# A change to a kernel

A Trainium2 kernel in raw Bass. Each change is traced through the code before it is run; then its result is given, and at the end why.

## The kernel

This version passes the check below.

~~~python
import concourse.bass as bass
from concourse import mybir
from contextlib import ExitStack
F32 = mybir.dt.float32
I32 = mybir.dt.int32
U32 = mybir.dt.uint32
ALU = mybir.AluOpType
ACT = mybir.ActivationFunctionType
def build_tower(nc, dense_ctx, ids, tables, W_top1, b_top1, W_top2, b_top2, W_top3, out):
    P = 128
    B, NF = ids.shape
    D = tables[0].shape[1]
    ND = dense_ctx.shape[1]
    NPAIR = NF * (NF - 1) // 2
    NZ, H1 = W_top1.shape
    H2 = W_top2.shape[1]
    assert D == P and B % P == 0 and NZ == NPAIR + ND and NF <= 32
    NT = B // P
    SLOTS = 2
    FP = 32
    SG = P // FP
    NG = P // SG
    TPB = 512 // P
    FGROUPS = [(f, min(TPB, NF - f)) for f in range(0, NF, TPB)]
    MGROUPS = [(m, min(TPB, NF - m)) for m in range(1, NF, TPB)]
    NFG, NMG = len(FGROUPS), len(MGROUPS)
    GPB = TPB
    NGB = NG // GPB
    KZ = [(k, min(P, NZ - k)) for k in range(0, NZ, P)]
    C1, C2 = H1 // P, H2 // P
    NB_ROWS = 2 * C2 + C1
    HC1 = C1 // 2
    assert HC1 == 2 and C2 == 2 and NT % SLOTS == 0 and NGB % 2 == 0
    with ExitStack() as ctx:
        def sb(name, shape, dt=F32):
            return ctx.enter_context(nc.sbuf_tensor(name, shape, dt))
        def psum(name, shape):
            return ctx.enter_context(nc.psum_tensor(name, shape, F32))
        def sem(name):
            return ctx.enter_context(nc.semaphore(name))
        idx = sb("idx", [P, NT, NF], I32)
        rows = sb("rows", [P, SLOTS, NF, D])
        cols = sb("cols", [P, SLOTS, P, FP])
        gram = sb("gram", [P, SLOTS, NF, NG])
        z = sb("z", [NG, SLOTS, SG, NZ])
        zT = sb("zT", [P, len(KZ), P])
        h1T = sb("h1T", [P, C1, P])
        h2T = sb("h2T", [P, C2, P])
        y = sb("y", [1, NT, NG, SG])
        w1 = sb("w1", [P, len(KZ), H1])
        w2 = sb("w2", [P, C1, H2])
        small_rows = sb("small_rows", [NB_ROWS, P])
        small = sb("small", [P, NB_ROWS])
        ident = sb("ident", [P, P])
        ps_cols = [psum(f"ps_cols{i}", [P, TPB, P]) for i in range(2)]
        ps_gram = [psum(f"ps_gram{i}", [P, GPB, P]) for i in range(2)]
        ps_pick = [psum(f"ps_pick{i}", [P, TPB, P]) for i in range(2)]
        ps_z = psum("ps_z", [P, 4, P])
        ps_h = psum("ps_h", [P, 4, P])
        bank_of = [ps_h, ps_z]
        ids_in = sem("ids_in")
        w1_in = sem("w1_in")
        w2_in = sem("w2_in")
        small_in = sem("small_in")
        dense_in = [sem(f"dense_in{s}") for s in range(SLOTS)]
        ident_zero = sem("ident_zero")
        ident_ready = sem("ident_ready")
        pad_ready = sem("pad_ready")
        rows_in = [[sem(f"rows_in{s}_{k}") for k in range(NFG)] for s in range(SLOTS)]
        small_turned = sem("small_turned")
        small_ready = sem("small_ready")
        rows_turned = sem("rows_turned")
        cols_ready = [sem("cols_ready_dve"), sem("cols_ready_act")]
        gram_made = sem("gram_made")
        gram_ready = [sem("gram_ready_dve"), sem("gram_ready_act")]
        gram_turned = sem("gram_turned")
        z_ready = [sem("z_ready_dve"), sem("z_ready_act")]
        z_turned = sem("z_turned")
        zT_ready = sem("zT_ready")
        h1_made = sem("h1_made")
        h1_ready = [sem("h1_ready_dve"), sem("h1_ready_act")]
        h2_made = sem("h2_made")
        h2_ready = [sem("h2_ready_dve"), sem("h2_ready_act")]
        y_made = sem("y_made")
        y_ready = sem("y_ready")
        out_done = sem("out_done")
        w3_col = C1 + C2
        block = ctx.enter_context(nc.Block())
        @block.sync
        def _(sp):
            sp.dma_start(idx[:], ids.rearrange("(t p) f -> p t f", p=P)).then_inc(ids_in, 16)
            sp.dma_start(small_rows[0:C1, :], b_top1.rearrange("(c p) -> c p", p=P)).then_inc(small_in, 16)
            sp.dma_start(small_rows[C1:C1 + C2, :], b_top2.rearrange("(c p) -> c p", p=P)).then_inc(small_in, 16)
            sp.dma_start(small_rows[w3_col:w3_col + C2, :],
                         W_top3.rearrange("(c p) one -> c (p one)", p=P)).then_inc(small_in, 16)
            nfull = NZ // P
            sp.dma_start(w1[:, 0:nfull, :],
                         W_top1[0:nfull * P, :].rearrange("(k p) o -> p k o", p=P)).then_inc(w1_in, 16)
            sp.dma_start(w1[0:NZ - nfull * P, nfull, :], W_top1[nfull * P:NZ, :]).then_inc(w1_in, 16)
            sp.dma_start(w2[:], W_top2.rearrange("(k p) o -> p k o", p=P)).then_inc(w2_in, 16)
            dense = dense_ctx.rearrange("(t g s) d -> t g s d", t=NT, s=SG)
            for t in range(NT):
                if t >= SLOTS:
                    sp.wait_ge(z_turned, t - SLOTS + 1)
                sp.dma_start(z[:, t % SLOTS, :, NPAIR:NZ], dense[t]).then_inc(dense_in[t % SLOTS], 16)
            sp.wait_ge(y_ready, NT)
            sp.dma_start(out.rearrange("b one -> one b"), y[:].rearrange("p t g s -> p (t g s)")).then_inc(out_done, 16)
            sp.wait_ge(out_done, 16)
        @block.gpsimd
        def _(pool):
            nc.gpsimd.memset(ident[:], 0.0).then_inc(ident_zero, 1)
            pool.wait_ge(ident_zero, 1)
            nc.gpsimd.affine_select(out=ident[:], in_=ident[:], compare_op=ALU.not_equal, fill=1.0, base=0,
                                    pattern=[[-1, P]], channel_multiplier=1).then_inc(ident_ready, 1)
            pool.wait_ge(ids_in, 16)
            for t in range(NT):
                for k, (f0, nf) in enumerate(FGROUPS):
                    if t >= SLOTS:
                        pool.wait_ge(rows_turned, NFG * (t - SLOTS) + k + 1)
                    for f in range(f0, f0 + nf):
                        nc.gpsimd.indirect_dma_start(
                            out=rows[:, t % SLOTS, f, :], out_offset=None, in_=tables[f],
                            in_offset=bass.IndirectOffsetOnAxis(ap=idx[:, t, f:f + 1].bitcast(U32), axis=0),
                        ).then_inc(rows_in[t % SLOTS][k], 16)
        @block.tensor
        def _(pe):
            pe.wait_ge(ident_ready, 1)
            pe.wait_ge(small_in, 48)
            nc.tensor.transpose(ps_z[:, 0, 0:NB_ROWS], small_rows[:, :],
                                ident[0:NB_ROWS, 0:NB_ROWS]).then_inc(small_turned, 1)
            pe.wait_ge(small_ready, 1)
            pe.wait_ge(pad_ready, 1)
            pe.wait_ge(w1_in, 32)
            pe.wait_ge(w2_in, 16)
            for pair in range(NT // SLOTS):
                for slot in range(SLOTS):
                    t = pair * SLOTS + slot
                    for k, (f0, nf) in enumerate(FGROUPS):
                        q = slot * NFG + k
                        pe.wait_ge(rows_in[slot][k], pair * (16 * nf) + 16 * nf)
                        pe.wait_ge(cols_ready[q % 2], pair * NFG + q // 2)
                        for j in range(nf):
                            last = nc.tensor.transpose(ps_cols[q % 2][:, j, :], rows[:, slot, f0 + j, :], ident[:])
                        last.then_inc(rows_turned, 1)
                    for e in range(2):
                        done = [q for q in range((slot + 1) * NFG) if q % 2 == e]
                        pe.wait_ge(cols_ready[e], pair * NFG + len(done))
                    for gb in range(NGB):
                        pe.wait_ge(gram_ready[gb % 2], t * (NGB // 2) + gb // 2)
                        for j in range(GPB):
                            s0 = (gb * GPB + j) * SG
                            group = cols[:, slot, s0:s0 + SG, :]
                            last = nc.tensor.matmul(
                                ps_gram[gb % 2][:, j, 0:SG * NF].rearrange("p (s m) -> p s m", s=SG),
                                group.rearrange("p s f -> p (s f)"), group[:, :, 0:NF], start=True, stop=True)
                        last.then_inc(gram_made, 1)
                    for e in range(2):
                        pe.wait_ge(gram_ready[e], t * (NGB // 2) + NGB // 2)
                    for k, (m0, nm) in enumerate(MGROUPS):
                        q = slot * NMG + k
                        pe.wait_ge(z_ready[q % 2], pair * NMG + q // 2)
                        for j in range(nm):
                            last = nc.tensor.transpose(ps_pick[q % 2][0:NG, j, :], gram[:, slot, m0 + j, :], ident[:])
                        last.then_inc(gram_turned, 1)
                    for e in range(2):
                        done = [q for q in range((slot + 1) * NMG) if q % 2 == e]
                        pe.wait_ge(z_ready[e], pair * NMG + len(done))
                    pe.wait_ge(dense_in[slot], pair * 16 + 16)
                    pe.wait_ge(y_ready, t)
                    for k, (k0, nk) in enumerate(KZ):
                        for s in range(SG):
                            last = nc.tensor.transpose(ps_z[0:nk, k, s * NG:(s + 1) * NG],
                                                       z[:, slot, s, k0:k0 + nk], ident[0:NG, 0:NG])
                    last.then_inc(z_turned, 1)
                    pe.wait_ge(zT_ready, t * 1 + 1)
                    for c in range(C1):
                        for k, (k0, nk) in enumerate(KZ):
                            last = nc.tensor.matmul(bank_of[c // HC1][:, c % HC1, :], w1[0:nk, k, c * P:(c + 1) * P], zT[0:nk, k, :],
                                                    start=(k == 0), stop=(k == len(KZ) - 1))
                        if c % HC1 == HC1 - 1:
                            last.then_inc(h1_made, 1)
                    for e in range(2):
                        pe.wait_ge(h1_ready[e], t + 1)
                    for c in range(C2):
                        for k in range(C1):
                            last = nc.tensor.matmul(bank_of[c][:, HC1, :], w2[:, k, c * P:(c + 1) * P], h1T[:, k, :],
                                                    start=(k == 0), stop=(k == C1 - 1))
                        last.then_inc(h2_made, 1)
                    for e in range(2):
                        pe.wait_ge(h2_ready[e], t + 1)
                    for k in range(C2):
                        last = nc.tensor.matmul(ps_z[0:1, 3, :], small[:, w3_col + k:w3_col + k + 1], h2T[:, k, :],
                                                start=(k == 0), stop=(k == C2 - 1))
                    last.then_inc(y_made, 1)
        def copies(eng, e, copy, relu, pair, slot):
            t = pair * SLOTS + slot
            for k, (f0, nf) in enumerate(FGROUPS):
                q = slot * NFG + k
                if q % 2 == e:
                    eng.wait_ge(rows_turned, pair * (SLOTS * NFG) + q + 1)
                    copy(cols[:, slot, :, f0:f0 + nf].rearrange("p b f -> p f b"),
                         ps_cols[e][:, 0:nf, :]).then_inc(cols_ready[e], 1)
            for gb in range(e, NGB, 2):
                eng.wait_ge(gram_made, t * NGB + gb + 1)
                for s in range(SG):
                    quad = slice(s * FP, (s + 1) * FP)
                    last = copy(gram[quad, slot, :, gb * GPB:(gb + 1) * GPB].rearrange("p m g -> p g m"),
                                ps_gram[e][quad, :, s * NF:(s + 1) * NF])
                last.then_inc(gram_ready[e], 1)
            for k, (m0, nm) in enumerate(MGROUPS):
                q = slot * NMG + k
                if q % 2 == e:
                    eng.wait_ge(gram_turned, pair * (SLOTS * NMG) + q + 1)
                    for j in range(nm):
                        m = m0 + j
                        last = copy(z[:, slot, :, m * (m - 1) // 2:m * (m + 1) // 2],
                                    ps_pick[e][0:NG, j, :].rearrange("p (s n) -> p s n", s=SG)[:, :, 0:m])
                    last.then_inc(z_ready[e], 1)
            if e == 0:
                eng.wait_ge(z_turned, t + 1)
                copy(zT[:, 0:NZ // P, :], ps_z[:, 0:NZ // P, :])
                copy(zT[0:NZ % P, NZ // P, :], ps_z[0:NZ % P, NZ // P, :]).then_inc(zT_ready, 1)
            eng.wait_ge(h1_made, t * 2 + e + 1)
            for j in range(HC1):
                c = e * HC1 + j
                last = relu(h1T[:, c, :], bank_of[e][:, j, :], small[:, c:c + 1])
            last.then_inc(h1_ready[e], 1)
            eng.wait_ge(h2_made, t * 2 + e + 1)
            relu(h2T[:, e, :], bank_of[e][:, HC1, :], small[:, C1 + e:C1 + e + 1]).then_inc(h2_ready[e], 1)
        @block.vector
        def _(dve):
            nc.vector.memset(cols[:, :, :, NF:FP], 0.0).then_inc(pad_ready, 1)
            dve.wait_ge(small_turned, 1)
            nc.vector.tensor_copy(small[:], ps_z[:, 0, 0:NB_ROWS]).then_inc(small_ready, 1)
            dve.wait_ge(small_ready, 1)
            def relu(o, i, bias):
                return nc.vector.tensor_scalar(o, i, bias, 0.0, ALU.add, ALU.max)
            with dve.Fori(0, NT // SLOTS) as pair:
                for slot in range(SLOTS):
                    copies(dve, 0, nc.vector.tensor_copy, relu, pair, slot)
        @block.scalar
        def _(act):
            act.wait_ge(small_ready, 1)
            def relu(o, i, bias):
                return nc.scalar.activation(o, i, ACT.Relu, bias=bias)
            with act.Fori(0, NT // SLOTS) as pair:
                for slot in range(SLOTS):
                    t = pair * SLOTS + slot
                    copies(act, 1, nc.scalar.copy, relu, pair, slot)
                    act.wait_ge(y_made, t + 1)
                    nc.scalar.copy(y[:, bass.ds(t, 1), :, :].rearrange("p t g s -> p (t s) g"),
                                   ps_z[0:1, 3, :].rearrange("p (s g) -> p s g", s=SG)).then_inc(y_ready, 1)
N_TABLES = 27
INPUTS = (["dense_ctx", "ids"] + [f"tbl_{i}" for i in range(N_TABLES)]
          + ["W_top1", "b_top1", "W_top2", "b_top2", "W_top3"])
def kernel(**inputs):
    import numpy as np
    import concourse.bacc as bacc
    from concourse.bass_utils import run_bass_kernel_spmd
    nc = bacc.Bacc("TRN2", target_bir_lowering=False, num_devices=1)
    arrays, args = {}, {}
    for name in INPUTS:
        a = np.ascontiguousarray(inputs[name])
        arrays[f"in_{name}"] = a
        args[name] = nc.dram_tensor(f"in_{name}", a.shape, mybir.dt.from_np(a.dtype), kind="ExternalInput").ap()
    out = nc.dram_tensor("out_y", (arrays["in_ids"].shape[0], 1), F32, kind="ExternalOutput").ap()
    build_tower(nc, args["dense_ctx"], args["ids"], [args[f"tbl_{i}"] for i in range(N_TABLES)],
                args["W_top1"], args["b_top1"], args["W_top2"], args["b_top2"], args["W_top3"], out)
    r = run_bass_kernel_spmd(nc, [arrays], core_ids=[0])
    return r.results[0]["out_y"]
~~~

## The check

Each version is built for the chip and then run in the instruction-level simulator with its race detector on. The run must end, and the outputs must be finite and agree with the reference within bounds. A version can fail by a data race, a semaphore race, a deadlock, NaN or inf, wrong values, a read of memory that it has not written, or a refusal by the build. The simulator fills memory that was never written with NaN and refuses most reads of bytes that still belong to an earlier tile. The race detector takes semaphore waits and drains, with what follows from them, as order. Queue order serves between TensorE's matmuls and transposes, except in the row-tile case below; on another engine it does not order a compute instruction's write after an earlier compute instruction's read, whatever the distance. It also counts as data races, when nothing orders them, two engines on one PSUM bank and 32-partition quadrant, reads included; two matmuls from different row tiles of one tiling mode into one bank and quadrant; and two Pool instructions in which different Q7 cores both read or both write the same 16 partitions, the cores being counted from each operand's start partition. A wait on an engine's compute instruction covers its earlier compute instructions. Most reads of SBUF or PSUM bytes last written under another tensor's name are refused, padding included.

## Change 1, to the kernel above

~~~diff
--- before.py
+++ after.py
@@ -6,6 +6,17 @@
 U32 = mybir.dt.uint32
 ALU = mybir.AluOpType
 ACT = mybir.ActivationFunctionType
+def arithmetic_runs(features, longest):
+    runs, i = [], 0
+    while i < len(features):
+        n, step = 1, 1
+        if i + 1 < len(features):
+            step = features[i + 1] - features[i]
+            while n < longest and i + n < len(features) and features[i + n] - features[i + n - 1] == step:
+                n += 1
+        runs.append((features[i], step, n))
+        i += n
+    return runs
 def build_tower(nc, dense_ctx, ids, tables, W_top1, b_top1, W_top2, b_top2, W_top3, out):
     P = 128
     B, NF = ids.shape
@@ -14,23 +25,84 @@
     NPAIR = NF * (NF - 1) // 2
     NZ, H1 = W_top1.shape
     H2 = W_top2.shape[1]
-    assert D == P and B % P == 0 and NZ == NPAIR + ND and NF <= 32
     NT = B // P
+    PAIR = 2
+    NPR = NT // PAIR
     SLOTS = 2
     FP = 32
     SG = P // FP
     NG = P // SG
     TPB = 512 // P
-    FGROUPS = [(f, min(TPB, NF - f)) for f in range(0, NF, TPB)]
-    MGROUPS = [(m, min(TPB, NF - m)) for m in range(1, NF, TPB)]
-    NFG, NMG = len(FGROUPS), len(MGROUPS)
-    GPB = TPB
-    NGB = NG // GPB
     KZ = [(k, min(P, NZ - k)) for k in range(0, NZ, P)]
+    LASTK = len(KZ) - 1
     C1, C2 = H1 // P, H2 // P
+    HC1 = C1 // 2
     NB_ROWS = 2 * C2 + C1
-    HC1 = C1 // 2
-    assert HC1 == 2 and C2 == 2 and NT % SLOTS == 0 and NGB % 2 == 0
+    w3_col = C1 + C2
+    assert D == P and B == NT * P and NT % PAIR == 0 and NZ == NPAIR + ND and NF <= FP
+    assert HC1 == 2 and C2 == 2
+    ONE_HOT = [13, 14, 15, 16, 22]
+    TP = 125
+    RPP = [tables[f].shape[0] // TP for f in ONE_HOT]
+    assert all(tables[f].shape[0] == TP * r for f, r in zip(ONE_HOT, RPP))
+    MAXR = max(RPP)
+    GATHERED = [f for f in range(NF) if f not in ONE_HOT]
+    LAST_PARTS = [(1, 16), (16, 24), (24, NF)]
+    PARTS = [[(1, NF)]] * (NT - 1) + [LAST_PARTS]
+    RUNS = [r for m0, m1 in [(0, 16), (16, 24), (24, NF)]
+            for r in arithmetic_runs([f for f in GATHERED if m0 <= f < m1], TPB)]
+    NR = len(RUNS)
+    def runs_below(m):
+        return sum(f0 < m for f0, _, _ in RUNS)
+    def groups_per_bank(part):
+        return min(512 // (SG * (part[1] - part[0])), NG // 2)
+    ORDER = []
+    def tile_stages(t, between):
+        made, stages = 0, []
+        for part in PARTS[t]:
+            need = runs_below(part[1])
+            while made < need:
+                stages.append(("turn", t, made))
+                made += 1
+            stages.append(("products", t, part))
+            stages.append(("pick", t, part))
+            if part[1] == NF and part[0] == 1:
+                stages += [("pairs", t, (0, LASTK + 1)), ("layer1", t, (0, LASTK + 1))]
+            elif part[1] == 24:
+                stages += [("pairs", t, (0, LASTK)), ("layer1", t, (0, LASTK))]
+            elif part[1] == NF:
+                stages += [("pairs", t, (LASTK, LASTK + 1)), ("layer1", t, (LASTK, LASTK + 1))]
+        stages.append(("rest", t, None))
+        for at, stage in sorted(between, key=lambda x: x[0], reverse=True):
+            stages.insert(at, stage)
+        return stages
+    def one_hots(pair, which):
+        return [("one_hot", pair, i) for i in which]
+    assert NPR == 2
+    ORDER += one_hots(0, [0, 1])
+    ORDER += tile_stages(0, [(1, s) for s in one_hots(0, [2])] + [(2, s) for s in one_hots(0, [3])]
+                         + [(3, s) for s in one_hots(0, [4])])
+    ORDER += tile_stages(1, [(0, s) for s in one_hots(1, [0])] + [(4, s) for s in one_hots(1, [1])])
+    ORDER += tile_stages(2, [(0, s) for s in one_hots(1, [2])] + [(2, s) for s in one_hots(1, [3])]
+                         + [(4, s) for s in one_hots(1, [4])])
+    ORDER += tile_stages(3, [])
+    turn_no = {(t, k): t * NR + k for t in range(NT) for k in range(NR)}
+    hot_no, work_no, work_end, pairs_no = {}, {}, {}, {}
+    n_work = 0
+    for stage in ORDER:
+        kind, t, what = stage
+        if kind == "one_hot":
+            hot_no[t, what] = len(hot_no)
+        if kind in ("products", "pick"):
+            uses = (NG // groups_per_bank(what) if kind == "products"
+                    else -(-(what[1] - what[0]) // TPB))
+            work_no[stage] = n_work
+            n_work += uses
+            work_end[stage] = n_work
+        if kind == "pairs":
+            pairs_no[stage] = len(pairs_no)
+    def uses_of(e, n):
+        return (n + 1 - e) // 2
     with ExitStack() as ctx:
         def sb(name, shape, dt=F32):
             return ctx.enter_context(nc.sbuf_tensor(name, shape, dt))
@@ -40,8 +112,8 @@
             return ctx.enter_context(nc.semaphore(name))
         idx = sb("idx", [P, NT, NF], I32)
         rows = sb("rows", [P, SLOTS, NF, D])
-        cols = sb("cols", [P, SLOTS, P, FP])
-        gram = sb("gram", [P, SLOTS, NF, NG])
+        cols = sb("cols", [P, NT, P, FP])
+        gram = sb("gram", [P, NF, NG])
         z = sb("z", [NG, SLOTS, SG, NZ])
         zT = sb("zT", [P, len(KZ), P])
         h1T = sb("h1T", [P, C1, P])
@@ -52,29 +124,40 @@
         small_rows = sb("small_rows", [NB_ROWS, P])
         small = sb("small", [P, NB_ROWS])
         ident = sb("ident", [P, P])
+        table = [sb(f"table{i}", [TP, RPP[i], D]) for i in range(len(ONE_HOT))]
+        row_no_int = sb("row_no_int", [P, 2, MAXR], I32)
+        row_no = {r: sb(f"row_no{r}", [P, r]) for r in sorted(set(RPP))}
+        wide_ids = sb("wide_ids", [P, 2, PAIR, P])
+        one_hot = sb("one_hot", [TP, 2, MAXR, PAIR * P])
         ps_cols = [psum(f"ps_cols{i}", [P, TPB, P]) for i in range(2)]
-        ps_gram = [psum(f"ps_gram{i}", [P, GPB, P]) for i in range(2)]
-        ps_pick = [psum(f"ps_pick{i}", [P, TPB, P]) for i in range(2)]
-        ps_z = psum("ps_z", [P, 4, P])
-        ps_h = psum("ps_h", [P, 4, P])
-        bank_of = [ps_h, ps_z]
+        ps_work = [psum(f"ps_work{i}", [P, 512]) for i in range(2)]
+        ps_z = psum("ps_z", [P, TPB, P])
+        ps_ids = psum("ps_ids", [P, PAIR, P])
+        ps_tower = [psum("ps_tower0", [P, TPB, P]), psum("ps_tower1", [P, TPB, P])]
+        ps_hot = ps_tower[1]
         ids_in = sem("ids_in")
         w1_in = sem("w1_in")
         w2_in = sem("w2_in")
         small_in = sem("small_in")
+        table_in = [sem(f"table_in{i}") for i in range(len(ONE_HOT))]
         dense_in = [sem(f"dense_in{s}") for s in range(SLOTS)]
         ident_zero = sem("ident_zero")
         ident_ready = sem("ident_ready")
+        row_no_made = sem("row_no_made")
+        row_no_ready = sem("row_no_ready")
         pad_ready = sem("pad_ready")
-        rows_in = [[sem(f"rows_in{s}_{k}") for k in range(NFG)] for s in range(SLOTS)]
+        rows_in = [[sem(f"rows_in{s}_{k}") for k in range(NR)] for s in range(SLOTS)]
         small_turned = sem("small_turned")
         small_ready = sem("small_ready")
+        wide_ready = sem("wide_ready")
+        ids_turned = sem("ids_turned")
+        hot_ready = sem("hot_ready")
+        hot_made = sem("hot_made")
+        hot_cols = sem("hot_cols")
         rows_turned = sem("rows_turned")
         cols_ready = [sem("cols_ready_dve"), sem("cols_ready_act")]
-        gram_made = sem("gram_made")
-        gram_ready = [sem("gram_ready_dve"), sem("gram_ready_act")]
-        gram_turned = sem("gram_turned")
-        z_ready = [sem("z_ready_dve"), sem("z_ready_act")]
+        work_made = sem("work_made")
+        work_out = [sem("work_out_dve"), sem("work_out_act")]
         z_turned = sem("z_turned")
         zT_ready = sem("zT_ready")
         h1_made = sem("h1_made")
@@ -84,15 +167,24 @@
         y_made = sem("y_made")
         y_ready = sem("y_ready")
         out_done = sem("out_done")
-        w3_col = C1 + C2
+        hot_base = [sum(RPP[:i]) for i in range(len(RPP))]
+        def hots_before(pair, i):
+            return sum(RPP[j] for (q, j), n in hot_no.items() if n < hot_no[pair, i])
         block = ctx.enter_context(nc.Block())
         @block.sync
         def _(sp):
             sp.dma_start(idx[:], ids.rearrange("(t p) f -> p t f", p=P)).then_inc(ids_in, 16)
-            sp.dma_start(small_rows[0:C1, :], b_top1.rearrange("(c p) -> c p", p=P)).then_inc(small_in, 16)
-            sp.dma_start(small_rows[C1:C1 + C2, :], b_top2.rearrange("(c p) -> c p", p=P)).then_inc(small_in, 16)
-            sp.dma_start(small_rows[w3_col:w3_col + C2, :],
-                         W_top3.rearrange("(c p) one -> c (p one)", p=P)).then_inc(small_in, 16)
+            wide = TP // 16 * 16
+            for i, f in enumerate(ONE_HOT):
+                whole = tables[f].rearrange("(p r) d -> p r d", p=TP)
+                sp.dma_start(table[i][0:wide], whole[0:wide]).then_inc(table_in[i], 16)
+                sp.dma_start(table[i][wide:TP], whole[wide:TP]).then_inc(table_in[i], 16)
+                if i == 0:
+                    sp.dma_start(small_rows[0:C1, :], b_top1.rearrange("(c p) -> c p", p=P)).then_inc(small_in, 16)
+                    sp.dma_start(small_rows[C1:C1 + C2, :],
+                                 b_top2.rearrange("(c p) -> c p", p=P)).then_inc(small_in, 16)
+                    sp.dma_start(small_rows[w3_col:w3_col + C2, :],
+                                 W_top3.rearrange("(c p) one -> c (p one)", p=P)).then_inc(small_in, 16)
             nfull = NZ // P
             sp.dma_start(w1[:, 0:nfull, :],
                          W_top1[0:nfull * P, :].rearrange("(k p) o -> p k o", p=P)).then_inc(w1_in, 16)
@@ -104,152 +196,258 @@
                     sp.wait_ge(z_turned, t - SLOTS + 1)
                 sp.dma_start(z[:, t % SLOTS, :, NPAIR:NZ], dense[t]).then_inc(dense_in[t % SLOTS], 16)
             sp.wait_ge(y_ready, NT)
-            sp.dma_start(out.rearrange("b one -> one b"), y[:].rearrange("p t g s -> p (t g s)")).then_inc(out_done, 16)
+            sp.dma_start(out.rearrange("b one -> one b"),
+                         y[:].rearrange("p t g s -> p (t g s)")).then_inc(out_done, 16)
             sp.wait_ge(out_done, 16)
         @block.gpsimd
         def _(pool):
             nc.gpsimd.memset(ident[:], 0.0).then_inc(ident_zero, 1)
+            for n, r in enumerate(row_no):
+                nc.gpsimd.iota(row_no_int[:, n, 0:r], pattern=[[1, r]], base=0,
+                               channel_multiplier=r).then_inc(row_no_made, 1)
             pool.wait_ge(ident_zero, 1)
             nc.gpsimd.affine_select(out=ident[:], in_=ident[:], compare_op=ALU.not_equal, fill=1.0, base=0,
                                     pattern=[[-1, P]], channel_multiplier=1).then_inc(ident_ready, 1)
             pool.wait_ge(ids_in, 16)
             for t in range(NT):
-                for k, (f0, nf) in enumerate(FGROUPS):
+                for k, (f0, step, n) in enumerate(RUNS):
                     if t >= SLOTS:
-                        pool.wait_ge(rows_turned, NFG * (t - SLOTS) + k + 1)
-                    for f in range(f0, f0 + nf):
+                        pool.wait_ge(rows_turned, turn_no[t - SLOTS, k] + 1)
+                    for f in range(f0, f0 + step * n, step):
                         nc.gpsimd.indirect_dma_start(
                             out=rows[:, t % SLOTS, f, :], out_offset=None, in_=tables[f],
                             in_offset=bass.IndirectOffsetOnAxis(ap=idx[:, t, f:f + 1].bitcast(U32), axis=0),
                         ).then_inc(rows_in[t % SLOTS][k], 16)
         @block.tensor
         def _(pe):
+            def spread_ids(pair, i):
+                n = hot_no[pair, i]
+                pe.wait_ge(wide_ready, n + 1)
+                if n:
+                    before = [q for q, m in hot_no.items() if m == n - 1][0]
+                    pe.wait_ge(hot_ready, hots_before(*before) + RPP[before[1]])
+                for b in range(PAIR):
+                    last = nc.tensor.transpose(ps_ids[:, b, :], wide_ids[:, n % 2, b, :], ident[:])
+                last.then_inc(ids_turned, 1)
+            def one_hot_products(pair, i):
+                n = hot_no[pair, i]
+                if n == 0:
+                    spread_ids(pair, i)
+                if pair == 0:
+                    pe.wait_ge(table_in[i], 32)
+                if n:
+                    pe.wait_ge(hot_cols, n)
+                tiles_done = sum(s[0] == "rest" for s in ORDER[:ORDER.index(("one_hot", pair, i))])
+                if tiles_done:
+                    pe.wait_ge(h2_ready[1], tiles_done)
+                for j in range(RPP[i]):
+                    if j == RPP[i] - 2 and n + 1 < len(hot_no):
+                        spread_ids(*[q for q, m in hot_no.items() if m == n + 1][0])
+                    pe.wait_ge(hot_ready, hots_before(pair, i) + j + 1)
+                    last = nc.tensor.matmul(ps_hot[:, 0:PAIR, :].rearrange("p b s -> p (b s)"),
+                                            table[i][:, j, :], one_hot[:, n % 2, j, :],
+                                            start=(j == 0), stop=(j == RPP[i] - 1))
+                last.then_inc(hot_made, 1)
+            def turn(t, k):
+                f0, step, n = RUNS[k]
+                u = turn_no[t, k]
+                pe.wait_ge(rows_in[t % SLOTS][k], 16 * n * (t // SLOTS + 1))
+                if u >= 2:
+                    pe.wait_ge(cols_ready[u % 2], u // 2)
+                for j in range(n):
+                    last = nc.tensor.transpose(ps_cols[u % 2][:, j, :], rows[:, t % SLOTS, f0 + step * j, :], ident[:])
+                last.then_inc(rows_turned, 1)
+            def products(t, part):
+                m0, m1 = part
+                for e in range(2):
+                    pe.wait_ge(cols_ready[e], uses_of(e, turn_no[t, runs_below(m1) - 1] + 1))
+                pe.wait_ge(hot_cols, max(n for (pair, _), n in hot_no.items() if pair == t // PAIR) + 1)
+                per = groups_per_bank(part)
+                for gb in range(NG // per):
+                    u = work_no["products", t, part] + gb
+                    if u >= 2:
+                        pe.wait_ge(work_out[u % 2], u // 2)
+                    for j in range(per):
+                        s0 = (gb * per + j) * SG
+                        group = cols[:, t, s0:s0 + SG, :]
+                        width = SG * (m1 - m0)
+                        last = nc.tensor.matmul(
+                            ps_work[u % 2][:, j * width:(j + 1) * width].rearrange("p (s m) -> p s m", s=SG),
+                            group.rearrange("p s f -> p (s f)"), group[:, :, m0:m1], start=True, stop=True)
+                    last.then_inc(work_made, 1)
+            def pick(t, part):
+                m0, m1 = part
+                for e in range(2):
+                    pe.wait_ge(work_out[e], uses_of(e, work_end["products", t, part]))
+                for b, m in enumerate(range(m0, m1, TPB)):
+                    u = work_no["pick", t, part] + b
+                    if b >= 2:
+                        pe.wait_ge(work_out[u % 2], u // 2)
+                    for j in range(min(TPB, m1 - m)):
+                        last = nc.tensor.transpose(ps_work[u % 2][0:NG, j * P:(j + 1) * P], gram[:, m + j, :], ident[:])
+                    last.then_inc(work_made, 1)
+            def pairs(t, chunks):
+                last_part = [p for p in PARTS[t] if chunks[1] > LASTK or p[1] <= 24][-1]
+                for e in range(2):
+                    pe.wait_ge(work_out[e], uses_of(e, work_end["pick", t, last_part]))
+                if chunks[1] > LASTK:
+                    pe.wait_ge(dense_in[t % SLOTS], 16 * (t // SLOTS + 1))
+                n = pairs_no["pairs", t, chunks]
+                if n:
+                    pe.wait_ge(zT_ready, n)
+                for k in range(*chunks):
+                    k0, nk = KZ[k]
+                    for s in range(SG):
+                        last = nc.tensor.transpose(ps_z[0:nk, k, s * NG:(s + 1) * NG],
+                                                   z[:, t % SLOTS, s, k0:k0 + nk], ident[0:NG, 0:NG])
+                last.then_inc(z_turned, 1)
+            def layer1(t, chunks):
+                pe.wait_ge(zT_ready, pairs_no["pairs", t, chunks] + 1)
+                if t == 0 and chunks[0] == 0:
+                    pe.wait_ge(w1_in, 32)
+                if chunks[0] == 0:
+                    if t:
+                        pe.wait_ge(y_ready, t)
+                    hots = sum(s[0] == "one_hot" for s in ORDER[:ORDER.index(("layer1", t, chunks))])
+                    pe.wait_ge(hot_cols, hots)
+                for c in range(C1):
+                    for k in range(*chunks):
+                        nk = KZ[k][1]
+                        last = nc.tensor.matmul(ps_tower[c // HC1][:, c % HC1, :], w1[0:nk, k, c * P:(c + 1) * P],
+                                                zT[0:nk, k, :], start=(k == 0 and c % HC1 == 0),
+                                                stop=(k == LASTK), skip_group_check=True)
+                    if chunks[1] > LASTK and c % HC1 == HC1 - 1:
+                        last.then_inc(h1_made, 1)
+            def rest_of_tower(t):
+                if t == 0:
+                    pe.wait_ge(w2_in, 16)
+                for e in range(2):
+                    pe.wait_ge(h1_ready[e], t + 1)
+                for c in range(C2):
+                    for k in range(C1):
+                        last = nc.tensor.matmul(ps_tower[c][:, HC1, :], w2[:, k, c * P:(c + 1) * P], h1T[:, k, :],
+                                                start=(k == 0), stop=(k == C1 - 1))
+                    last.then_inc(h2_made, 1)
+                for k in range(C2):
+                    pe.wait_ge(h2_ready[k], t + 1)
+                    if k == 0:
+                        pe.wait_ge(h2_ready[1], t + 1)
+                    last = nc.tensor.matmul(ps_tower[0][0:1, HC1 + 1, :], small[:, w3_col + k:w3_col + k + 1],
+                                            h2T[:, k, :], start=(k == 0), stop=(k == C2 - 1))
+                last.then_inc(y_made, 1)
             pe.wait_ge(ident_ready, 1)
             pe.wait_ge(small_in, 48)
             nc.tensor.transpose(ps_z[:, 0, 0:NB_ROWS], small_rows[:, :],
                                 ident[0:NB_ROWS, 0:NB_ROWS]).then_inc(small_turned, 1)
             pe.wait_ge(small_ready, 1)
-            pe.wait_ge(pad_ready, 1)
-            pe.wait_ge(w1_in, 32)
-            pe.wait_ge(w2_in, 16)
-            for pair in range(NT // SLOTS):
-                for slot in range(SLOTS):
-                    t = pair * SLOTS + slot
-                    for k, (f0, nf) in enumerate(FGROUPS):
-                        q = slot * NFG + k
-                        pe.wait_ge(rows_in[slot][k], pair * (16 * nf) + 16 * nf)
-                        pe.wait_ge(cols_ready[q % 2], pair * NFG + q // 2)
-                        for j in range(nf):
-                            last = nc.tensor.transpose(ps_cols[q % 2][:, j, :], rows[:, slot, f0 + j, :], ident[:])
-                        last.then_inc(rows_turned, 1)
-                    for e in range(2):
-                        done = [q for q in range((slot + 1) * NFG) if q % 2 == e]
-                        pe.wait_ge(cols_ready[e], pair * NFG + len(done))
-                    for gb in range(NGB):
-                        pe.wait_ge(gram_ready[gb % 2], t * (NGB // 2) + gb // 2)
-                        for j in range(GPB):
-                            s0 = (gb * GPB + j) * SG
-                            group = cols[:, slot, s0:s0 + SG, :]
-                            last = nc.tensor.matmul(
-                                ps_gram[gb % 2][:, j, 0:SG * NF].rearrange("p (s m) -> p s m", s=SG),
-                                group.rearrange("p s f -> p (s f)"), group[:, :, 0:NF], start=True, stop=True)
-                        last.then_inc(gram_made, 1)
-                    for e in range(2):
-                        pe.wait_ge(gram_ready[e], t * (NGB // 2) + NGB // 2)
-                    for k, (m0, nm) in enumerate(MGROUPS):
-                        q = slot * NMG + k
-                        pe.wait_ge(z_ready[q % 2], pair * NMG + q // 2)
-                        for j in range(nm):
-                            last = nc.tensor.transpose(ps_pick[q % 2][0:NG, j, :], gram[:, slot, m0 + j, :], ident[:])
-                        last.then_inc(gram_turned, 1)
-                    for e in range(2):
-                        done = [q for q in range((slot + 1) * NMG) if q % 2 == e]
-                        pe.wait_ge(z_ready[e], pair * NMG + len(done))
-                    pe.wait_ge(dense_in[slot], pair * 16 + 16)
-                    pe.wait_ge(y_ready, t)
-                    for k, (k0, nk) in enumerate(KZ):
+            pe.wait_ge(pad_ready, 2)
+            do = {"one_hot": one_hot_products, "turn": turn, "products": products, "pick": pick,
+                  "pairs": pairs, "layer1": layer1}
+            for kind, t, what in ORDER:
+                if kind == "rest":
+                    rest_of_tower(t)
+                else:
+                    do[kind](t, what)
+        def copies(eng, e, copy, relu, kind, t, what):
+            if kind == "turn":
+                f0, step, n = RUNS[what]
+                u = turn_no[t, what]
+                if u % 2 == e:
+                    eng.wait_ge(rows_turned, u + 1)
+                    copy(cols[:, t, :, f0:f0 + step * (n - 1) + 1:step].rearrange("p b f -> p f b"),
+                         ps_cols[e][:, 0:n, :]).then_inc(cols_ready[e], 1)
+            if kind == "products":
+                m0, m1 = what
+                per, width = groups_per_bank(what), m1 - m0
+                for gb in range(NG // per):
+                    u = work_no[kind, t, what] + gb
+                    if u % 2 == e:
+                        eng.wait_ge(work_made, u + 1)
+                        made = ps_work[e][:, 0:per * SG * width].rearrange("p (g s m) -> p g s m", s=SG, m=width)
                         for s in range(SG):
-                            last = nc.tensor.transpose(ps_z[0:nk, k, s * NG:(s + 1) * NG],
-                                                       z[:, slot, s, k0:k0 + nk], ident[0:NG, 0:NG])
-                    last.then_inc(z_turned, 1)
-                    pe.wait_ge(zT_ready, t * 1 + 1)
-                    for c in range(C1):
-                        for k, (k0, nk) in enumerate(KZ):
-                            last = nc.tensor.matmul(bank_of[c // HC1][:, c % HC1, :], w1[0:nk, k, c * P:(c + 1) * P], zT[0:nk, k, :],
-                                                    start=(k == 0), stop=(k == len(KZ) - 1))
-                        if c % HC1 == HC1 - 1:
-                            last.then_inc(h1_made, 1)
-                    for e in range(2):
-                        pe.wait_ge(h1_ready[e], t + 1)
-                    for c in range(C2):
-                        for k in range(C1):
-                            last = nc.tensor.matmul(bank_of[c][:, HC1, :], w2[:, k, c * P:(c + 1) * P], h1T[:, k, :],
-                                                    start=(k == 0), stop=(k == C1 - 1))
-                        last.then_inc(h2_made, 1)
-                    for e in range(2):
-                        pe.wait_ge(h2_ready[e], t + 1)
-                    for k in range(C2):
-                        last = nc.tensor.matmul(ps_z[0:1, 3, :], small[:, w3_col + k:w3_col + k + 1], h2T[:, k, :],
-                                                start=(k == 0), stop=(k == C2 - 1))
-                    last.then_inc(y_made, 1)
-        def copies(eng, e, copy, relu, pair, slot):
-            t = pair * SLOTS + slot
-            for k, (f0, nf) in enumerate(FGROUPS):
-                q = slot * NFG + k
-                if q % 2 == e:
-                    eng.wait_ge(rows_turned, pair * (SLOTS * NFG) + q + 1)
-                    copy(cols[:, slot, :, f0:f0 + nf].rearrange("p b f -> p f b"),
-                         ps_cols[e][:, 0:nf, :]).then_inc(cols_ready[e], 1)
-            for gb in range(e, NGB, 2):
-                eng.wait_ge(gram_made, t * NGB + gb + 1)
-                for s in range(SG):
-                    quad = slice(s * FP, (s + 1) * FP)
-                    last = copy(gram[quad, slot, :, gb * GPB:(gb + 1) * GPB].rearrange("p m g -> p g m"),
-                                ps_gram[e][quad, :, s * NF:(s + 1) * NF])
-                last.then_inc(gram_ready[e], 1)
-            for k, (m0, nm) in enumerate(MGROUPS):
-                q = slot * NMG + k
-                if q % 2 == e:
-                    eng.wait_ge(gram_turned, pair * (SLOTS * NMG) + q + 1)
-                    for j in range(nm):
-                        m = m0 + j
-                        last = copy(z[:, slot, :, m * (m - 1) // 2:m * (m + 1) // 2],
-                                    ps_pick[e][0:NG, j, :].rearrange("p (s n) -> p s n", s=SG)[:, :, 0:m])
-                    last.then_inc(z_ready[e], 1)
-            if e == 0:
-                eng.wait_ge(z_turned, t + 1)
-                copy(zT[:, 0:NZ // P, :], ps_z[:, 0:NZ // P, :])
-                copy(zT[0:NZ % P, NZ // P, :], ps_z[0:NZ % P, NZ // P, :]).then_inc(zT_ready, 1)
-            eng.wait_ge(h1_made, t * 2 + e + 1)
-            for j in range(HC1):
-                c = e * HC1 + j
-                last = relu(h1T[:, c, :], bank_of[e][:, j, :], small[:, c:c + 1])
-            last.then_inc(h1_ready[e], 1)
-            eng.wait_ge(h2_made, t * 2 + e + 1)
-            relu(h2T[:, e, :], bank_of[e][:, HC1, :], small[:, C1 + e:C1 + e + 1]).then_inc(h2_ready[e], 1)
+                            quad = slice(s * FP, (s + 1) * FP)
+                            last = copy(gram[quad, m0:m1, gb * per:(gb + 1) * per].rearrange("p m g -> p g m"),
+                                        made[quad, :, s, :])
+                        last.then_inc(work_out[e], 1)
+            if kind == "pick":
+                m0, m1 = what
+                for b, mb in enumerate(range(m0, m1, TPB)):
+                    u = work_no[kind, t, what] + b
+                    if u % 2 == e:
+                        eng.wait_ge(work_made, u + 1)
+                        for m in range(mb, min(mb + TPB, m1)):
+                            picked = ps_work[e][0:NG, (m - mb) * P:(m - mb + 1) * P]
+                            last = copy(z[:, t % SLOTS, :, m * (m - 1) // 2:m * (m + 1) // 2],
+                                        picked.rearrange("p (s n) -> p s n", s=SG)[:, :, 0:m])
+                        last.then_inc(work_out[e], 1)
+            if kind == "pairs" and e == 0:
+                eng.wait_ge(z_turned, pairs_no[kind, t, what] + 1)
+                if what[0] < LASTK:
+                    last = copy(zT[:, what[0]:LASTK, :], ps_z[:, what[0]:LASTK, :])
+                if what[1] > LASTK:
+                    nk = KZ[LASTK][1]
+                    last = copy(zT[0:nk, LASTK, :], ps_z[0:nk, LASTK, :])
+                last.then_inc(zT_ready, 1)
+            if kind == "rest":
+                eng.wait_ge(h1_made, t * 2 + e + 1)
+                for j in range(HC1):
+                    c = e * HC1 + j
+                    last = relu(h1T[:, c, :], ps_tower[e][:, j, :], small[:, c:c + 1])
+                last.then_inc(h1_ready[e], 1)
+                eng.wait_ge(h2_made, t * 2 + e + 1)
+                relu(h2T[:, e, :], ps_tower[e][:, HC1, :], small[:, C1 + e:C1 + e + 1]).then_inc(h2_ready[e], 1)
         @block.vector
         def _(dve):
-            nc.vector.memset(cols[:, :, :, NF:FP], 0.0).then_inc(pad_ready, 1)
+            def relu(o, i, bias):
+                return nc.vector.tensor_scalar(o, i, bias, 0.0, ALU.add, ALU.max)
+            nc.vector.memset(cols[:, 0:NT - 1, :, NF:FP], 0.0).then_inc(pad_ready, 1)
+            nc.vector.memset(cols[:, NT - 1, :, LAST_PARTS[0][1]:FP], 0.0).then_inc(pad_ready, 1)
+            dve.wait_ge(row_no_made, len(row_no))
+            for n, r in enumerate(row_no):
+                nc.vector.tensor_copy(row_no[r][:], row_no_int[:, n, 0:r]).then_inc(row_no_ready, 1)
             dve.wait_ge(small_turned, 1)
             nc.vector.tensor_copy(small[:], ps_z[:, 0, 0:NB_ROWS]).then_inc(small_ready, 1)
             dve.wait_ge(small_ready, 1)
-            def relu(o, i, bias):
-                return nc.vector.tensor_scalar(o, i, bias, 0.0, ALU.add, ALU.max)
-            with dve.Fori(0, NT // SLOTS) as pair:
-                for slot in range(SLOTS):
-                    copies(dve, 0, nc.vector.tensor_copy, relu, pair, slot)
+            dve.wait_ge(row_no_ready, len(row_no))
+            for kind, t, what in ORDER:
+                if kind == "one_hot":
+                    n = hot_no[t, what]
+                    dve.wait_ge(ids_turned, n + 1)
+                    if n >= 2:
+                        dve.wait_ge(hot_made, n - 1)
+                    for j in range(RPP[what]):
+                        nc.vector.tensor_scalar(one_hot[:, n % 2, j, :], ps_ids[0:TP, :, :].rearrange("p b s -> p (b s)"),
+                                                row_no[RPP[what]][0:TP, j:j + 1], None,
+                                                ALU.is_equal).then_inc(hot_ready, 1)
+                copies(dve, 0, nc.vector.tensor_copy, relu, kind, t, what)
         @block.scalar
         def _(act):
-            act.wait_ge(small_ready, 1)
             def relu(o, i, bias):
                 return nc.scalar.activation(o, i, ACT.Relu, bias=bias)
-            with act.Fori(0, NT // SLOTS) as pair:
-                for slot in range(SLOTS):
-                    t = pair * SLOTS + slot
-                    copies(act, 1, nc.scalar.copy, relu, pair, slot)
+            def widen(n):
+                pair, i = [q for q, m in hot_no.items() if m == n][0]
+                if n >= 2:
+                    act.wait_ge(ids_turned, n - 1)
+                f = ONE_HOT[i]
+                one = idx[:, pair * PAIR:(pair + 1) * PAIR, f:f + 1]
+                nc.scalar.copy(wide_ids[:, n % 2, :, :], one.to_broadcast([P, PAIR, P])).then_inc(wide_ready, 1)
+            act.wait_ge(ids_in, 16)
+            widen(0)
+            widen(1)
+            act.wait_ge(small_ready, 1)
+            for kind, t, what in ORDER:
+                copies(act, 1, nc.scalar.copy, relu, kind, t, what)
+                if kind == "one_hot":
+                    n = hot_no[t, what]
+                    act.wait_ge(hot_made, n + 1)
+                    nc.scalar.copy(cols[:, t * PAIR:(t + 1) * PAIR, :, ONE_HOT[what]],
+                                   ps_hot[:, 0:PAIR, :]).then_inc(hot_cols, 1)
+                    if n + 2 < len(hot_no):
+                        widen(n + 2)
+                if kind == "rest":
                     act.wait_ge(y_made, t + 1)
-                    nc.scalar.copy(y[:, bass.ds(t, 1), :, :].rearrange("p t g s -> p (t s) g"),
-                                   ps_z[0:1, 3, :].rearrange("p (s g) -> p s g", s=SG)).then_inc(y_ready, 1)
+                    nc.scalar.copy(y[:, t, :, :].rearrange("p g s -> p s g"),
+                                   ps_tower[0][0:1, HC1 + 1, :].rearrange("p (s g) -> p s g", s=SG)).then_inc(y_ready, 1)
 N_TABLES = 27
 INPUTS = (["dense_ctx", "ids"] + [f"tbl_{i}" for i in range(N_TABLES)]
           + ["W_top1", "b_top1", "W_top2", "b_top2", "W_top3"])
~~~

### Trace

1. Inventory of the diff, in order.
- `arithmetic_runs` groups gathered features.
- The schedule constants `ONE_HOT`, `RUNS`, `LAST_PARTS`, `ORDER` and the numbering tables are new.
- `cols` grows to NT tiles and `gram` shrinks to one buffer. `table`, `row_no_int`, `row_no`, `wide_ids` and `one_hot` are new in SBUF.
- PSUM becomes `ps_cols` x2, `ps_work` x2, `ps_z`, `ps_ids` and `ps_tower` x2, with `ps_hot` naming `ps_tower[1]`.
- Semaphores for tables, row numbers, wide ids, one-hots and work are added; the gram and z pairs go.
- SP loads tables, Pool adds iota, PE follows `ORDER`, DVE makes masks, and ACT widens ids and copies the hot columns.

2. Constants. `NPR == 2` gives NT=4. NF=27 gives NPAIR=351. Runs: (0,1,4), (4,1,4), (8,1,4), (12,1,1), (17,1,4), (21,2,2), (24,1,3), so NR=7. The step-2 run covers 21 and 23. The gather's `range(21, 25, 2)` and the copy's `21:24:2` both name exactly those. `runs_below` gives 4, 6, 7 for 16, 24, 27.

3. Bank packing. Groups per bank: full part 512//104=4; (1,16) 512//60=8; (16,24) 16; (24,27) min(42,16)=16. Columns used are 416, 480, 512 and 192, all within one bank. NG/per is 8, 4, 2, 2, exact divisions.

4. PSUM total: seven tensors of 2 KiB and `ps_ids` of 1 KiB, eight banks when each begins a bank. Could `ps_ids` make `ps_tower0` straddle? The allocator's padding is not printed, so this stays a residual doubt.

5. SBUF. Known pieces: rows 27648, cols 65536, z about 11.6K, w1 6144, the rest about 16K, near 127 KB. Tables add 512 bytes per RPP unit and `one_hot` 2048·MAXR. The table sizes are not printed, so no total can be formed. At MAXR=8 there is ample room.

6. Turns. `rows_turned` rises in (t,k) order, and tile 3 also turns 0..3, 4..5, 6. Turn u waits `cols_ready[u % 2]` at u//2: u=2 waits 1, u=15 waits 7, u=27 waits 13. These equal the earlier uses of that parity. Pool at t=2, k=0 waits for 1, so rows are overwritten only after the transpose. PE's `16 * n * (t // SLOTS + 1)` is the full count, with no later gather in flight on that semaphore.

7. One-hot values. Iota gives p·r+j, and the table view `(p r) d` puts row p·r+j at [p, j]. Transposed wide ids give id[s] on every partition. The matmul of [125,128] with [125,256] gives [d, (b s)], which goes to `cols[:, 2*pair:2*pair+2, :, f]`. Int32 goes to fp32 in `widen` and the row-number copy; small ids are exact. The scalar is [125,1] fp32, and masks are written on partitions 0..124, exactly those read.

8. One-hot handshakes. ACT makes wide 0 and 1 first. PE spreads 0 at n=0. During n, at `RPP[i] - 2`, it spreads n+1, after `wide_ready` n+2 and every mask of n. Is there a cycle? DVE's masks of n need `ids_turned` n+1, already reached, and `hot_made` n-1, the product of n-2. Widen(n+1) follows ACT's copy of n-1, and PE waits `hot_cols` n before starting n. The chain closes without a cycle. An RPP of 1 would skip the spread, but the sizes are not printed. Buffers n%2 are freed by `hot_made` n-1 and `ids_turned` n-1 respectively.

9. Sharing `ps_hot` with `ps_tower[1]`. Could a one-hot fall between layer1 and rest? Insertions are at positions 0..4, while in tiles 0..2 turns occupy 0..6, so none does. One-hot (1,0) waits `h2_ready[1]` 1, which covers ACT's last read of that bank. Layer1 waits `hot_cols`: 5 at t=0, 7 at t=1, 10 at t=2. No bank conflict arises here.

10. Does layer1 accumulate rightly? Start is set only for k=0 with c=0 and c=2. The Trainium skill's PSUM page says first_mm clears the whole bank's bits on the quadrants the matmul writes, and a later matmul without it overwrites clear columns. Thus c=1, k=0 overwrites and c=0's completed sum stays. In tile 3 chunks 0..1 run first and chunk 2 adds later. Between them only `ps_cols`, `ps_work` and `ps_z` are written, so no bits in the tower banks are cleared.

11. Work uses. Tiles 0..2 take 15 each. Tile 3 takes 45..48, 49..52, 53..54, 55..56, 57..58, 59. Each product u waits u//2 on its parity. Pick waits all products, then u//2 from b=2. Its first two uses are covered by the full wait. Reader and writer of each `ps_work` bank alternate under semaphores.

12. Single `gram`. Products' copies of t+1 wait `work_made`, which PE raises after pick(t) on its ordered queue. All four quadrants and all 32 groups are written before pick. The write after read is closed.

13. Tile 3 partial products read all 32 features. Who writes 16..31 first? `memset(cols[:, NT - 1, :, 16:FP])` does, and PE waits `pad_ready` 2. Features 16 and 22 come from ACT after `hot_made`, hence after the pad; products wait `hot_cols` 10. Copies of 17.. wait `rows_turned` raised after the earlier products and pick. Rows n≥m are never taken by `[:, :, 0:m]`, so early zeros are harmless.

14. Split pairs in tile 3. With NZ in 352..384, LASTK=2. Chunks 0..1 need columns 0..255; m up to 23 fills 0..275. The last chunk waits the (24,27) pick and dense. ND is not printed; the `ps_z[0:1, 3, :]` placement in the old code is consistent with three chunks without proving it. With four chunks the split would read too early.

15. `zT` and `ps_z`. z_turned runs 1..5, matching `pairs_no + 1`. PE waits `zT_ready` n before reusing `ps_z`, and DVE's write to `zT` waits a PE instruction after the earlier layer1. SP's dense load waits 1 and 2 for tiles 2 and 3, the right tiles.

16. Tail. The y matmul goes to `ps_tower[0]` column 3 after both h2_ready; ACT reads it, and next layer1 waits `y_ready` t. DVE's next read there follows `h1_made`. h1T and h2T rewrites follow PE's earlier reads. SP's final wait of 4 is met.

17. Pool and DMA. Iota writes its own buffer, and all Pool operands start at partition 0, so cores align. Each table semaphore gets two increments of 16, waited at 32. `row_no_int` holds two sizes; more distinct RPPs would overrun, but sizes are unseen.

18. Weighing. No fault is met on the printed lines. The residual doubts are `ps_ids` padding, ND and table sizes. The riskiest new access is the one-hot product into `ps_tower[1]`, closed by `pe.wait_ge(h2_ready[1], tiles_done)` and layer1's `hot_cols` wait. The forecast is a pass.

Verdict before the run: it passes the check (chance of passing: 84 in 100).

### Result

The version passed the check.

## Why change 1 passed

A near version read memory that it had not written, or went out of bounds:

~~~text
RuntimeError: Attempt to read data for sbuf tensor cols (id: 8) accessed memory that's partially uninitialized
~~~

From that version to this one:

~~~diff
--- before.py
+++ after.py
@@ -341,5 +341,5 @@
                                 ident[0:NB_ROWS, 0:NB_ROWS]).then_inc(small_turned, 1)
             pe.wait_ge(small_ready, 1)
-            pe.wait_ge(pad_ready, 1)
+            pe.wait_ge(pad_ready, 2)
             do = {"one_hot": one_hot_products, "turn": turn, "products": products, "pick": pick,
                   "pairs": pairs, "layer1": layer1}
@@ -401,5 +401,6 @@
             def relu(o, i, bias):
                 return nc.vector.tensor_scalar(o, i, bias, 0.0, ALU.add, ALU.max)
-            nc.vector.memset(cols[:, :, :, NF:FP], 0.0).then_inc(pad_ready, 1)
+            nc.vector.memset(cols[:, 0:NT - 1, :, NF:FP], 0.0).then_inc(pad_ready, 1)
+            nc.vector.memset(cols[:, NT - 1, :, LAST_PARTS[0][1]:FP], 0.0).then_inc(pad_ready, 1)
             dve.wait_ge(row_no_made, len(row_no))
             for n, r in enumerate(row_no):
~~~

The place easiest to break is tile 3's first product. `LAST_PARTS` starts with `(1, 16)`, so PE multiplies after turns 0..3 only, yet the stationary operand is the whole `group`, all 32 features. By then features 0..12 are turned and `ONE_HOT` supplies 13..16 and 22; 17..21 and 23..26 are still missing.

`nc.vector.memset(cols[:, NT - 1, :, LAST_PARTS[0][1]:FP], 0.0)` fills 16..31 first, and `pe.wait_ge(pad_ready, 2)` covers both memsets. The zeros do no harm: the pick copies keep only `[:, :, 0:m]`, and each later part is multiplied again after its own turns.

The near version cleared only `NF:FP`, 27..31, in every tile. Its message names `cols` as "partially uninitialized", which fits those nine features of tile 3. That tile 3's first product is the reader is likely, since the message names no instruction. Tiles 0..2 turn every run before their products and need only 27..31.

The deciding rule, that a plain matmul may not read never-written bytes in the simulator, comes from the stated check and the message.

On a chip. No chip run of this version is shown, and a pass in the simulator leaves that open.

The trace in hindsight. The forecast was right. Step 13 decided it: it asked who writes 16..31 of tile 3 and closed on the memset and `pad_ready` 2, the lines the near version lacks.

Step 5 is false in one sum: "the rest about 16K". `idx`, `gram`, `zT`, `h1T`, `h2T`, `y`, `w2`, `small_rows`, `small`, `ident` and `wide_ids` come to 17744 bytes, so the subtotal is near 128.7 KB; the space conclusion stands.

Steps 4, 5, 8, 14 and 17 rested on an unprinted allocator, table sizes or ND. The pass settles for these inputs that PSUM and SBUF fit, the one-hot spreads ran, the split chunks read written columns, and `row_no_int` sufficed.

To carry over. When a kernel starts multiplying before all of a tile's features are in place, compare the full extent of the stationary operand, not just the columns used, with what is written by then, and check that the zero fill and its wait cover the gap.
